# A change to a kernel

A Trainium2 kernel in raw Bass. Each change is traced through the code before it is run; then its result is given, and at the end why.

## The inputs

From the reference program:

~~~python
kernel_name = 'mk_macaron_d1_jaxref_r8_83ef56'
~~~

The reference program's inputs, by name, type and shape:

~~~text
L0_attn_x: float32 [8, 512, 128]
L0_attn_wq: float32 [128, 128]
L0_attn_bq: float32 [128]
L0_attn_wk: float32 [128, 128]
L0_attn_bk: float32 [128]
L0_attn_wv: float32 [128, 128]
L0_attn_bv: float32 [128]
L0_attn_wo: float32 [128, 128]
L0_attn_bo: float32 [128]
L0_attn_gamma: float32 [128]
L0_attn_beta: float32 [128]
L0_ffn_router_w: float32 [64, 128]
L0_ffn_w_gate: float32 [64, 128, 96]
L0_ffn_w_up: float32 [64, 128, 96]
L0_ffn_w_down: float32 [64, 96, 128]
L0_ffn_ws_gate_up: float32 [128, 192]
L0_ffn_ws_down: float32 [96, 128]
~~~

## The kernel

This version passes the check below. Parts that the changes do not touch are left out, as marked.

~~~python
from contextlib import ExitStack
import concourse.bass as bass
from concourse import mybir
F32 = mybir.dt.float32
BF16 = mybir.dt.bfloat16
U32 = mybir.dt.uint32
I32 = mybir.dt.int32
ALU = mybir.AluOpType
ACT = mybir.ActivationFunctionType
X = mybir.AxisListType.X
P = 128
def macaron_kernel(nc, x_in, wq, bq, wk, bk, wv, bv, wo, bo, gamma, beta,
                   router_w, w_gate, w_up, w_down, ws_gate_up, ws_down, out):
    B, S, D = x_in.shape
    T = B * S
    NT = T // P
    E, _, F = w_gate.shape
    K8, C = 8, 64
# ... lines 19 to 26 stand in the diff
    NH = P // HS
    NPART = 3
    NR = NPART * NPART * HD
    MR = P - 2
    BT = 4
    NB = T // BT
    SCALE = float(HD) ** -0.5
    LN_EPS = 1e-5
# ... lines 35 to 47 stand in the diff
        def sem(name):
            return ctx.enter_context(nc.semaphore(name))
        def wait(eng, s, value):
            if isinstance(s, Event):
                s, value = s.sem, value + s.base
            if isinstance(value, int) and value <= 0:
                return
            eng.wait_ge(s, value)
        def wait_each(eng, *waits):
            ready, taken = [], []
            for s, value in waits:
                if isinstance(s, Event):
                    s, value = s.sem, value + s.base
                if not isinstance(value, int):
                    count = eng.alloc_register()
# ... lines 63 to 72 left out
        def wait_apart(eng, *waits):
            wait_each(eng, (s_cst, 1), *waits)
        x_sb = sb("x_sb", [P, NT, D])
        z_sb = sb("z_sb", [P, NT * D])
        xT_all = z_sb[:]
        wg_sb = sb("wg_sb", [P, E, F])
        wu_sb = sb("wu_sb", [P, E, F])
        wd_sb = sb("wd_sb", [F, E, D])
        wsgu_sb = sb("wsgu_sb", [P, 2 * F])
        wsd_sb = sb("wsd_sb", [F, D])
        rw_sb = sb("rw_sb", [E, D])
# ... lines 84 to 94 stand in the diff
        xn_sb = sb("xn_sb", [P, 2, GT, D])
        arena = sb("arena", [P, AW])
        used = [0]
        def carve(words, start=None):
            if start is not None:
                used[0] = start
            a = used[0]
            used[0] += words
            assert used[0] <= AW, used[0]
            return arena[:, a:a + words]
# ... lines 105 to 111 left out
        lists = carve(2 * NT * E)
        key = lists[:, 0:NT * E // 2].bitcast(BF16)
        KT = lists[:, NT * E:NT * E + NB // 2]
        candidates = lists[0:E, NT * E // 2:NT * E // 2 + BT * C]
        small = lists[0:E, NT * E + NB // 2:NT * E + NB // 2 + (3 + BT) * C]
        block_top = small[:, 0:C]
        block_bits, block_key = [small[:, i * C:(i + 1) * C].bitcast(I32) for i in (1, 2)]
        block_bit = [small[:, (3 + b) * C:(4 + b) * C].bitcast(I32) for b in range(BT)]
        cand = carve(C)
        merged = carve(2 * C)
# ... lines 122 to 137 stand in the diff
        k_st = [carve(QC // 2).bitcast(BF16) for i in range(NBUF)]
# ... lines 139 to 148 stand in the diff
        res_r = [carve(2 * P) for _ in range(2)]
        part_r = [carve(3 * P).bitcast(BF16) for _ in range(2)]
        ctx_r = [carve(H * HS) for _ in range(2)]
        num_r = [carve(P) for _ in range(2)]
        den2_r = [carve(P) for _ in range(2)]
        cT_r = [carve(P) for _ in range(2)]
        mx_r = [carve(NH * 4) for _ in range(2)]
        mhl_r = [carve(NH * 4).bitcast(BF16) for _ in range(2)]
# ... lines 157 to 170 left out
        rstdz = sb("rstdz", [P, NT])
        negm = sb("negm", [P, NT])
        psum = ctx.enter_context(nc.psum_tensor("psum", [P, 8 * 512], F32))
        bank = [psum[:, i * 512:(i + 1) * 512] for i in range(8)]
        s_x = [sem(f"x_loaded{c}") for c in range(4)]
        s_wr = sem("router_loaded")
        s_wsh = sem("shared_loaded")
# ... lines 178 to 202 stand in the diff
        class Event:
            def __init__(self, name, p):
                self.sem, self.base = ffn_sems[name], p * totals[name]
        class Ffn:
            def __init__(self, p):
# ... lines 208 to 220 left out
                self.rnd = n("list_step")
                self.slp = n("slots_transposed")
                self.idx = n("indices_ready")
                self.shp, self.shs, self.shh = n("shared_up_in_psum"), n("shared_silu"), n("shared_hidden")
                self.shc = n("shared_up_copied")
                self.sho, self.shy, self.shx = n("shared_out_in_psum"), n("shared_out_copied"), n("shared_added")
                self.gat = [n(f"gathered{i}") for i in range(NGB)]
# ... lines 228 to 243 stand in the diff
        a_zb = sem("a_residual_ready")
        a_xb = sem("a_x_plus_beta")
        a_use = sem("a_misc_written")
# ... lines 247 to 275 left out
        def _(sp):
            for c in range(4):
                part = slice(c * NT // 4, (c + 1) * NT // 4)
                sp.dma_start(x_sb[:, part, :], x_rows.rearrange("(i p) d -> p i d", p=P)[:, part, :]).then_inc(s_x[c], 16)
# ... lines 280 to 290 stand in the diff
                sp.dma_start(wqk_raw[:, i * D:(i + 1) * D], w).then_inc(s_watt, 16)
                sp.dma_start(bqk_sb[:, i:i + 1], b.rearrange("(j d o) -> d j o", d=HD, o=1), allow_slow_non_contiguous=True).then_inc(s_watt, 16)
            for jj in range(4):
                sp.dma_start(bv_sb[jj * 32:(jj + 1) * 32, :].rearrange("p (k d) -> p k d", k=4),
                             bv.rearrange("(o k jj d) -> jj o k d", o=1, k=4, jj=4)[jj].to_broadcast([32, 4, HD]))\
# ... lines 296 to 302 stand in the diff
                    wait(sp, f.xn, g + 1)
                    sp.dma_start(rows[:, bass.ds(g * GT, GT), 0:D], xn_sb[:, r, :, :]).then_inc(f.xns[r].sem, 16)
                def store_w(g, r):
                    wait(sp, f.w, g + 1)
                    sp.dma_start(rows[:, bass.ds(g * GT, GT), D:XW], w_r[r].rearrange("p (i e) -> p i e", i=GT))\
                      .then_inc(f.ws[r].sem, 16)
# ... lines 309 to 347 stand in the diff
                    sp.dma_start(q_st[r][MR:P, :], mT_r[r % 2]).then_inc(a_mrow[r], 16)
                def stack_store(t, r):
                    sp.wait_ge(a_parts, t + 1)
                    sp.dma_start(parts_dram[r].rearrange("g c p s -> p (g c) s"),
                                 part_r[r % 2].rearrange("p (c s) -> p c s", s=HS)).then_inc(a_pst, 16)
                def stack_load(t, r):
                    wait_each(sp, (a_ST, 16 * (t - 3)), (a_pst, 16 * t + 16))
                    parts = parts_dram[r].rearrange("g c (d j) s -> (c d) g (j s)", d=HD)
                    for b in range(NPART):
                        first = b * NPART * HD
                        sp.dma_start(q_st[r][first:first + NPART * HD, :], parts[0:NPART * HD]).then_inc(a_stk[r], 16)
# ... lines 359 to 361 left out
                        if b:
                            sp.dma_start(k_st[r][first + kept:first + NPART * HD, :],
                                         parts[NPART * HD:(NPART + b) * HD]).then_inc(a_stk[r], 16)
# ... lines 365 to 367 left out
                def ctx_load(t, r):
                    wait_each(sp, (a_use, use("o", t - 2) + 1 if not isinstance(t, int) or t >= 2 else 0),
                              (a_cst, 16 * t + 16))
                    for k, dst in enumerate((num_r, den2_r)):
                        src = ctx_dram[r].rearrange("(g x) c -> g (x c)", g=NH)[:, k * HD * 512:(k + 1) * HD * 512]
                        sp.dma_start(dst[r % 2].rearrange("p (g s) -> p g s", g=NH),
                                     src.rearrange("g (p s) -> p g s", s=HS)).then_inc(a_cd[r % 2], 16)
# ... lines 375 to 381 left out
                def step(n, r, end=NT):
# ... lines 383 to 390 left out
                        stack_store(n + 4, r)
                    if mid or n >= 1:
# ... lines 393 to 399 stand in the diff
                for n in range(NT - NBUF, NT):
                    step(n, n % NBUF)
                ctx_store(NT - 1, (NT - 1) % NBUF)
                ctx_load(NT - 1, (NT - 1) % NBUF)
            ffn(ffns[0])
            attention()
# ... lines 406 to 412 stand in the diff
            for t in (ident, identb):
                pool.affine_select(out=t[:], in_=t[:], compare_op=ALU.not_equal, fill=1.0, base=0,
                                   pattern=[[-1, P]], channel_multiplier=1).then_inc(s_cst, 1)
            f32 = dict(allow_small_or_imprecise_dtypes=True)
            pool.memset(weight_of[:], 0.0).then_inc(s_blk1, 1)
            for b in range(BT):
                pool.wait_ge(s_blk1, b + 1)
                pool.affine_select(out=weight_of[:], in_=weight_of[:], compare_op=ALU.not_equal, fill=float(2 ** b), base=-b,
                                   pattern=[[-BT, P // BT]], channel_multiplier=1).then_inc(s_blk1, 1)
            pool.wait_ge(s_blk1, BT + 1)
            for half in range(2):
                if half:
                    pool.wait_ge(s_blk, half)
# ... lines 426 to 437 stand in the diff
                    wait(pool, f.xns[r], 16 * ((g - r) // 2) if isinstance(g, int) else 8 * (g - r))
                    wait(pool, f.xtp, g - 1)
                    pool.tensor_tensor(xn, x_sb[:, bass.ds(g * GT, GT), :],
                                       mv[:, bass.ds(g * GT, GT), 0:1].to_broadcast([P, GT, D]),
                                       ALU.subtract).then_inc(f.cen.sem, 1)
# ... lines 443 to 449 stand in the diff
                with pool.Fori(1, NG // 2) as i:
                    for r in range(2):
                        normalise(2 * i + r, r)
                def shared_mul(g, r):
                    wait(pool, f.shx, g - 1)
# ... lines 455 to 457 left out
                    pool.tensor_tensor(shh[r][0:F, :], shs[r][0:F, :], shu[r][0:F, :], ALU.mult).then_inc(f.shh.sem, 1)
                def shared_add(g, r):
                    wait(pool, f.shh, g + 2 if not isinstance(g, int) or g + 2 < NG else NG)
                    wait(pool, f.shy, g + 1)
                    xs = x_sb[:, bass.ds(g * GT, GT), :]
                    pool.tensor_tensor(xs, xs, shy[r].rearrange("p (i d) -> p i d", i=GT), ALU.add).then_inc(f.shx.sem, 1)
# ... lines 464 to 466 left out
                with pool.Fori(1, NG // 2) as i:
# ... lines 468 to 470 left out
                shared_add(NG - 1, 1)
                wait(pool, f.shx, NG)
                wait(pool, f.idx, 1)
# ... lines 474 to 480 stand in the diff
                                            in_offset=bass.IndirectOffsetOnAxis(ap=gidx[:, k:k + 1], axis=0),
                                            ).then_inc(f.gat[k % NGB].sem, 16)
# ... lines 483 to 516 stand in the diff
                pool.memset(v_all, 0.0).then_inc(s_vst, 1)
                pool.wait_ge(s_vst, 1)
                pool.memset(v_all.rearrange("p (a c) -> p a c", c=32)[:, :, HD:2 * HD], 1.0).then_inc(s_vini, 1)
                pool.wait_ge(s_vini, 2)
            def center(t, r):
                xt = x_sb[:, bass.ds(t, 1), :].rearrange("p a d -> p (a d)")
                wait(pool, a_rs, 1 if isinstance(t, int) else 0)
                wait(pool, a_use, use("x", t - 2) + 1 if not isinstance(t, int) or t >= 2 else 0)
# ... lines 525 to 530 left out
                pool.tensor_tensor(z_sb[:, bass.ds(t * P, P)], xn_r[r % 2], bo_sb[:], ALU.add).then_inc(a_zb, 1)
                pool.tensor_tensor(xt, xt, beta_sb[:], ALU.add).then_inc(a_xb, 1)
# ... lines 533 to 566 left out
        def _(dve):
# ... lines 568 to 579 left out
            def v_copy(t, r):
# ... lines 581 to 583 left out
                dve.tensor_tensor(v_r[r][:, :, :, 0:HD], bank[7][:, 0:P].rearrange("p (g k c) -> p g k c", g=NH, k=4),
                                  b, ALU.add).then_inc(a_read, 1)
            def ffn(f):
                variance(0, NT, f.stat, f.aggr, f.ve)
                inverse_std(0, NT, 1, f.sd, f.rs)
                def route(g, r):
# ... lines 590 to 595 left out
                    dve.tensor_reduce(m_r[r], lg, X, ALU.max).then_inc(f.mx.sem, 1)
# ... lines 597 to 607 left out
                    dve.tensor_scalar(kk[:, bass.ds(g * GT, GT), :], d, 0.5, None, ALU.is_gt).then_inc(f.key.sem, 1)
                    dve.scalar_tensor_tensor(out=e_r[r], in0=d_r[r], scalar=0.5, in1=e_r[r],
                                             op0=ALU.is_gt, op1=ALU.mult).then_inc(f.es.sem, 1)
                    wait(dve, f.es, g + 1)
                    dve.tensor_reduce(den_r[r], e, X, ALU.add).then_inc(f.den.sem, 1)
                    wait(dve, f.den, g + 1)
                    dve.reciprocal(den_r[r], den_r[r]).then_inc(f.rden.sem, 1)
                    wait(dve, f.rden, g + 1)
                    wait(dve, f.ws[r], 16 * ((g - r) // 2) if isinstance(g, int) else 8 * (g - r))
# ... lines 617 to 623 stand in the diff
                    for r in range(2):
                        route(2 * i + r, r)
                step = [0]
                def link(ins):
# ... lines 628 to 635 stand in the diff
                dve.wait_ge(s_blk, 2)
                wait(dve, f.ktp, 1)
                link(dve.scalar_tensor_tensor(out=KT, in0=bank[7][:], scalar=1.0, in1=block_base[:], op0=ALU.min, op1=ALU.mult))
                link(dve.tensor_tensor(KT, KT, bank[7][:], ALU.add))
                top_list(cand, KT)
                link(dve.tensor_copy(merged[0:E, 0:C], cand[0:E, :]))
                link(dve.tensor_copy(merged[0:E, C:2 * C], cand[E:2 * E, :]))
# ... lines 643 to 646 left out
                for b in range(BT):
                    dve.tensor_scalar(block_bit[b], block_bits, b, 1, ALU.logical_shift_right, ALU.bitwise_and)\
                       .then_inc(f.rnd.sem, 1)
                step[0] += BT
                wait(dve, f.rnd, step[0])
                for b in range(BT):
                    dve.scalar_tensor_tensor(out=candidates[:, b * C:(b + 1) * C], in0=block_key, scalar=float(b),
# ... lines 654 to 716 stand in the diff
                for i in range(2):
# ... lines 718 to 724 stand in the diff
                    if g == 1:
                        inverse_std(0, GT, 1, a_sd, a_rs)
# ... lines 727 to 730 left out
            def attention():
                variance(GT, NT, a_stat, a_aggr, a_ve)
                inverse_std(GT, NT, 2, a_sd, a_rs)
                def row_max(t, r, p):
                    dve.wait_ge(a_S, 8 * t + (p + 1))
                    src = psum[:, (p % 2) * 1024:(p % 2) * 1024 + 1024].rearrange("p (a k) -> p a k", a=2)
                    dve.tensor_reduce(mx_r[r % 2][:, 2 * p:2 * p + 2], src, X, ALU.max).then_inc(a_mx, 1)
                def max_high(t, r):
                    dve.wait_ge(a_mx, 8 * t + 8)
                    dve.tensor_copy(mhl_r[r % 2][:, 0:4 * NH], mx_r[r % 2]).then_inc(a_hi, 1)
# ... lines 741 to 744 left out
                def ctx_div(t, r):
# ... lines 746 to 748 left out
                    wait(dve, a_use, use("o", t - 2) + 1 if not isinstance(t, int) or t >= 2 else 0)
                    dve.tensor_tensor(cT_r[r % 2], num_r[r % 2], den2_r[r % 2], ALU.mult).then_inc(a_ct, 1)
                def z_add(t):
# ... lines 752 to 754 left out
                    dve.tensor_tensor(z, bank[7][:, 0:P], z, ALU.add).then_inc(a_read, 1)
# ... lines 756 to 806 left out
                for g in range(NG):
                    z = z_sb[:, g * GT * P:(g + 1) * GT * P].rearrange("p (i d) -> p i d", i=GT)
                    xs = x_sb[:, g * GT:(g + 1) * GT, :]
# ... lines 810 to 824 left out
        def _(act):
# ... lines 826 to 829 left out
            def ffn(f):
                wait(act, f.ve, 1)
                act.activation(rstd[:], rstd[:], ACT.Sqrt).then_inc(f.sd.sem, 1)
                def route(g, r):
                    wait(act, f.xtp, g + 1)
                    wait(act, f.lg, g - 1)
                    act.activation(xT_r[r], bank[r][:], ACT.Copy).then_inc(f.xts.sem, 1)
                    act.activation(xT_all[:, bass.ds(g * (GT * P), GT * P)], bank[r][:], ACT.Copy).then_inc(f.xts.sem, 1)
# ... lines 838 to 845 left out
                def shared_up(g, r):
# ... lines 847 to 849 left out
                    act.activation(shu[r][0:F, :], bank[2 + r][0:F, :], ACT.Copy).then_inc(f.shc.sem, 1)
                def shared_out(g, r):
                    wait(act, f.sho, g + 1)
                    wait(act, f.shx, g - 1)
                    act.activation(shy[r], bank[4 + r][:], ACT.Copy, scale=0.5).then_inc(f.shy.sem, 1)
# ... lines 855 to 857 left out
                with act.Fori(1, NG // 2) as i:
                    for r in range(2):
# ... lines 860 to 865 stand in the diff
                    wait(act, f.gu, q - 1)
                    act.activation(gT[r], bank[r][:, 0:2 * P], ACT.Copy).then_inc(f.gts.sem, 1)
# ... lines 868 to 873 stand in the diff
                    act.activation(rstd[:, first:last], rstd[:, first:last], ACT.Sqrt).then_inc(a_sd, 1)
                std(0, GT, 1)
                def xT_copy(t, r):
                    act.wait_ge(a_use, use("x", t) + 1)
                    act.activation(xTt_r[r % 2], bank[7][:, 0:P], ACT.Copy).then_inc(a_read, 1)
                def qk_copy(t, r):
                    act.wait_ge(a_use, use("q", t) + 1)
                    wait(act, a_parts, t - 1)
                    for i in range(2):
                        ins = act.activation(qk_r[r % 2][:, i * P:(i + 1) * P], bank[7][:, i * P:(i + 1) * P],
                                             ACT.Identity, bias=bqk_sb[:, i:i + 1])
                    ins.then_inc(a_read, 1)
                def max_copy(t, r):
# ... lines 887 to 889 left out
                    act.activation(mT_r[r % 2], bank[7][0:32, 0:P // 2].bitcast(BF16), ACT.Copy).then_inc(a_read, 1)
                def ctx_copy(t, r):
# ... lines 892 to 894 left out
                    act.activation(ctx_r[r % 2], bank[6][:, :], ACT.Copy).then_inc(a_cx, 1)
                def step(n, r, end=NT):
                    mid = not isinstance(n, int)
                    for tau in range(16):
# ... lines 899 to 902 left out
                        act.activation(p_r[tau % NPB], bank[4 + tau % 2][:, :], ACT.Exp, scale=SCALE).then_inc(a_P, 1)
# ... lines 904 to 935 left out
        def _(pe):
            def ffn(f):
                def route(g, r):
                    wait(pe, f.xn, g + 1)
                    wait(pe, f.xts, 2 * (g - 1))
                    for j in range(GT):
                        ins = pe.transpose(bank[r][:, j * P:(j + 1) * P], xn_sb[:, r, j, :], ident[:])
# ... lines 943 to 945 left out
                    for j in range(GT):
                        ins = pe.matmul(bank[2 + r][:, j * E:(j + 1) * E], xT_r[r][:, j * P:(j + 1) * P], rwT[:],
# ... lines 948 to 955 left out
                for u in range(NT // 2):
                    if u % 4 == 0:
                        wait(pe, f.key, (2 * u + 8) // GT)
                    ins = pe.matmul(bank[7][:, u * (P // BT):(u + 1) * (P // BT)], key[:, u * P:(u + 1) * P], weight_of[:],
                                    start=True, stop=True)
                ins.then_inc(f.ktp.sem, 1)
# ... lines 962 to 968 left out
                def down(g, r):
                    wait(pe, f.shh, g + 1)
                    wait(pe, f.shy, g - 1)
                    for j in range(GT):
                        ins = pe.matmul(bank[4 + r][:, j * D:(j + 1) * D], shh[r][0:F, j * P:(j + 1) * P], wsd_sb[:],
                                        start=True, stop=True)
                    ins.then_inc(f.sho.sem, 1)
                wait(pe, f.xts, 2 * NG)
# ... lines 977 to 979 left out
                with pe.Fori(1, NG // 2) as i:
                    up(2 * i, 0)
                    down(2 * i - 1, 1)
# ... lines 983 to 989 stand in the diff
                    r = q % 2
                    wait(pe, f.gts, q - 1)
                    for j in range(2):
                        k = 2 * q + j
                        wait(pe, f.gat[k % NGB], 16 * (k // NGB + 1))
                        ins = pe.transpose(bank[r][:, j * P:(j + 1) * P], gat[k % NGB][:, 0:D], ident[:])
                    ins.then_inc(f.gtp.sem, 1)
                def down_e(q):
                    r = q % 2
                    wait(pe, f.hid, q + 1)
                    wait(pe, f.ys, 4 * (q - 1))
                    for j in range(2):
                        for half in range(2):
                            e = 4 * q + 2 * j + half
                            rows = slice(half * C, (half + 1) * C)
                            ins = pe.matmul(bank[4 + r][rows, j * D:(j + 1) * D],
# ... lines 1006 to 1013 stand in the diff
                    wait(pe, f.gts, q + 1)
                    wait(pe, f.hid, q - 1)
                    for w, off in ((wg_sb, 0), (wu_sb, 4 * C)):
                        for m in range(4):
                            ins = pe.matmul(bank[2 + r][0:F, off + m * C:off + (m + 1) * C], w[:, 4 * q + m, :],
                                            gT[r][:, m * C:(m + 1) * C], start=True, stop=True)
                    ins.then_inc(f.gu.sem, 1)
                    if q + 1 < NP2 // 2:
# ... lines 1022 to 1028 stand in the diff
            pe.wait_ge(s_rws, 1)
            def attention():
                def misc(kind, t):
                    i = use(kind, t)
# ... lines 1033 to 1037 left out
                def qk(t, r):
                    misc("q", t)
                    for i in range(2):
                        ins = pe.matmul(bank[7][:, i * P:(i + 1) * P], wqk_sb[:, i * D:(i + 1) * D], xTt_r[r % 2],
                                        start=True, stop=True)
                    ins.then_inc(a_use, 1)
                def v(t, r):
                    misc("v", t)
                    for g in range(NH):
                        for jj in range(4):
                            ins = pe.matmul(bank[7][jj * 32:(jj + 1) * 32, g * 32:(g + 1) * 32],
# ... lines 1049 to 1051 left out
                    ins.then_inc(a_use, 1)
# ... lines 1053 to 1060 left out
                def scores(t, r, tau):
# ... lines 1062 to 1066 left out
                    rows = slice(0, MR)
                    ins = pe.matmul(bank[tau % 4][:, :], heads(q_st[r], rows, g)[:, qt * P:(qt + 1) * P],
# ... lines 1069 to 1071 left out
                def scores_t(t, r, tau):
# ... lines 1073 to 1076 left out
                    rows = slice(0, P)
# ... lines 1078 to 1080 left out
                def pv(t, r, kt):
# ... lines 1082 to 1085 left out
                    for g in range(NH):
                        ins = pe.matmul(bank[6][32 * g:32 * g + 32, :], v_r[r][:, g, kt, :], p_r[(4 * kt + g) % NPB],
                                        start=(kt == 0), stop=(kt == 3), tile_position=(0, 32 * g))
                    ins.then_inc(a_PV, 1)
                def step(n, r, end=NT):
                    mid = not isinstance(n, int)
                    at = lambda k: (r + k) % NBUF
                    for tau in range(16):
# ... lines 1094 to 1106 left out
                        if tau == 3 and (mid or n >= 1):
                            pv(n - 1, at(-1), 3)
# ... lines 1109 to 1115 stand in the diff
                    if t < 3:
                        v(t, t)
                for t in range(3):
# ... lines 1119 to 1156 left out
~~~

## The check

Each version is built for the chip and then run in the instruction-level simulator with its race detector on. The run must end, and the outputs must be finite and agree with the reference within bounds. A version can fail by a data race, a semaphore race, a deadlock, NaN or inf, wrong values, a read of memory that it has not written, or a refusal by the build. The simulator fills memory that was never written with NaN and refuses most reads of bytes that still belong to an earlier tile.

## Change 1, to the kernel above

~~~diff
--- before.py
+++ after.py
@@ -19,8 +19,7 @@
     NP2 = E // 2
     GT = 4
     NG = NT // GT
-    NACC = 4
-    ACC = T + C
+    NQ = E // 4
     XW = D + E
     H, HD = 16, 8
     HS = S // H
@@ -35,13 +34,14 @@
     NBUF = 4
     NPB = 8
     AW = 19072
-    assert 2 * NACC == NPB and NH * HS == P and C * 2 == P and T % (P * GT) == 0
+    assert NH * HS == P and C * 2 == P and T % (P * GT) == 0
     x_rows = x_in.rearrange("b s d -> (b s) d")
     out_rows = out.rearrange("b s d -> (b s) d")
     xw_dram = [nc.dram_tensor(f"dispatch_rows{p}", [T, XW], F32, kind="Internal").ap() for p in range(2)]
     parts_dram = nc.dram_tensor("qk_parts", [4, NH, 2 * NPART, P, HS], BF16, kind="Internal").ap()
     ctx_dram = nc.dram_tensor("ctx", [4, P, 512], F32, kind="Internal").ap()
-    acc_dram = [nc.dram_tensor(f"routed_sums{p}", [NACC * ACC, D], F32, kind="Internal").ap() for p in range(2)]
+    acc_dram = [nc.dram_tensor(f"sums{p}", [T + 2 * P, D], F32, kind="Internal").ap() for p in range(2)]
+    list_dram = [nc.dram_tensor(f"lists{p}", [E, C], F32, kind="Internal").ap() for p in range(2)]
     with ExitStack() as ctx:
         def sb(name, shape, dt=F32):
             return ctx.enter_context(nc.sbuf_tensor(name, shape, dt))
@@ -84,11 +84,14 @@
         rwT = sb("rwT", [P, E])
         ident = sb("ident", [P, P])
         identb = sb("identb", [P, P], BF16)
-        zeros = sb("zeros", [P, 10 * D])
         weight_of = sb("weight_of", [P, P // BT], BF16)
         block_base = sb("block_base", [P, NB // 2])
-        slot_c = sb("slot_c", [P, 1])
-        acc_off = sb("acc_off", [P, NP2])
+        spare = sb("spare", [P, 2])
+        again = [sb(f"again{i}", [P, 2]) for i in range(2)]
+        row_f = [sb(f"row_f{i}", [P, 4]) for i in range(2)]
+        sidx = sb("sidx", [P, NP2], U32)
+        sums_sb = sb("sums_sb", [P, 4 * D])
+        sum_r = [sums_sb[:, i * 2 * D:(i + 1) * 2 * D] for i in range(2)]
         stats = sb("stats", [P, NT, 6])
         mv = sb("mv", [P, NT, 2])
         rstd = sb("rstd", [P, NT])
@@ -122,16 +125,14 @@
         slots = carve(C)
         kc = carve(NP2)
         tokf = carve(NP2)
-        emp = carve(NP2)
         gidx = carve(NP2).bitcast(U32)
-        sidx = carve(NP2).bitcast(U32)
         NGB = 16
         gat = [carve(XW) for _ in range(NGB)]
         gT = [carve(2 * P) for _ in range(2)]
         sil = [carve(4 * C) for _ in range(2)]
         hid = [carve(4 * C) for _ in range(2)]
-        NYB = 4
-        y_r = [carve(D) for _ in range(NYB)]
+        y_r = [carve(2 * D) for _ in range(2)]
+        same = [carve(3 * P) for _ in range(2)]
         shh = [carve(GT * P) for _ in range(2)]
         QC = H * P
         q_st = [carve(QC // 2, 0 if i == 0 else None).bitcast(BF16) for i in range(NBUF)]
@@ -139,10 +140,10 @@
         p_r = [carve(H * HS) for _ in range(NPB)]
         v_all = carve(NBUF * NH * 4 * 32)
         v_r = [v_all[:, i * NH * 128:(i + 1) * NH * 128].rearrange("p (g k c) -> p g k c", g=NH, k=4) for i in range(NBUF)]
-        acc_r = p_r
+        list_row = lists
         shs = [xT_r[0], xT_r[1]]
-        shu = [acc_r[0], acc_r[1]]
-        shy = [acc_r[2], acc_r[3]]
+        shu = [p_r[0], p_r[1]]
+        shy = [p_r[2], p_r[3]]
         xn_r = [carve(P) for _ in range(2)]
         xTt_r = [carve(P) for _ in range(2)]
         qk_r = [carve(2 * P) for _ in range(2)]
@@ -178,25 +179,28 @@
         s_wexp = sem("experts_loaded")
         s_cst = sem("constants_ready")
         s_cst1 = sem("constants_step")
-        s_zero = sem("zeros_ready")
         s_blk = sem("block_constants_ready")
         s_blk1 = sem("block_constants_step")
         s_rwp = sem("router_transposed")
         s_rws = sem("router_copied")
-        s_acc0 = [sem(f"sums_zeroed{p}") for p in range(2)]
+        s_again = sem("again_cleared")
         s_out = sem("out_stored")
         totals = dict(stats_done=NT, var_ready=NT, eps_added=1, std_ready=1, rstd_ready=1,
                       xn_ready=NG, xT_in_psum=NG, xT_copied=2 * NG, logits_in_psum=NG, row_max=NG, shifted_logits=NT,
                       top8_found=NT, top8_marked=NT, keys_ready=NG, exp_ready=NG, masked_exp=NG, exp_sum=NG,
-                      exp_recip=NG, weights_ready=NG, keys_transposed=1, list_step=65,
+                      exp_recip=NG, weights_ready=NG, keys_transposed=1, list_step=61,
                       slots_transposed=1, indices_ready=1, shared_up_in_psum=NG, shared_up_copied=NG, shared_silu=NG, shared_hidden=NG,
                       shared_out_in_psum=NG, shared_out_copied=NG, shared_added=NG, x_centered=NG, slotsT_in_psum=NP2 // 2, slotsT_copied=NP2 // 2,
                       gate_up_in_psum=NP2 // 2, silu_ready=NP2 // 2, hidden_ready=NP2 // 2, y_in_psum=NP2 // 2,
-                      y_weighted=2 * NP2, sums_step=2 * NG, sums_paired=NG, sums_added=NG)
+                      y_weighted=2 * NP2, pairs_matched=2 * NQ, repeats_found=3 * NQ, rows_step=2 * NQ, rows_ready=NQ, sums_in_psum=NQ,
+                      sums_copied=NQ, slots_listed=1)
         for i in range(2):
             totals[f"xn_stored{i}"] = totals[f"weights_stored{i}"] = 16 * NG // 2
-            totals[f"scattered{i}"] = 16 * NP2 // 2
-            totals[f"sums_loaded{i}"] = 16 * NACC * NG // 2
+            totals[f"base_stored{i}"] = 16 * NG // 2
+        for i in range(4):
+            totals[f"lists_loaded{i}"] = 16
+        totals["lists_stored"] = 16
+        totals["scattered"] = 16 * NP2
         for i in range(NGB):
             totals[f"gathered{i}"] = 16 * NP2 // NGB
         ffn_sems = {name: sem(name) for name in totals}
@@ -228,16 +232,20 @@
                 self.gtp, self.gts = n("slotsT_in_psum"), n("slotsT_copied")
                 self.gu, self.sil, self.hid = n("gate_up_in_psum"), n("silu_ready"), n("hidden_ready")
                 self.y, self.ys = n("y_in_psum"), n("y_weighted")
-                self.sca = [n(f"scattered{i}") for i in range(2)]
-                self.accl = [n(f"sums_loaded{i}") for i in range(2)]
-                self.pair = n("sums_paired")
-                self.add, self.acca = n("sums_step"), n("sums_added")
+                self.eq, self.dup = n("pairs_matched"), n("repeats_found")
+                self.rst, self.row = n("rows_step"), n("rows_ready")
+                self.sm, self.smc = n("sums_in_psum"), n("sums_copied")
+                self.lst, self.lsd = n("slots_listed"), n("lists_stored")
+                self.lrow = [n(f"lists_loaded{i}") for i in range(4)]
+                self.base = [n(f"base_stored{i}") for i in range(2)]
+                self.sca = n("scattered")
         ffns = [Ffn(0), Ffn(1)]
         s_watt = sem("att_weights_loaded")
         s_wqk = sem("wqk_permuted")
         s_vini = sem("v_ring_filled")
         s_kini = sem("k_stacks_filled")
         s_vst = sem("v_ring_step")
+        s_xl = [sem(f"x_reloaded{g}") for g in range(NG)]
         a_xc = sem("a_x_centered")
         a_stat, a_aggr, a_ve, a_sd, a_rs = sem("a_stats"), sem("a_var"), sem("a_eps"), sem("a_std"), sem("a_rstd")
         a_xn = sem("a_xn_ready")
@@ -280,11 +288,6 @@
             sp.dma_start(rw_sb[:], router_w).then_inc(s_wr, 16)
             sp.dma_start(wsgu_sb[:], ws_gate_up).then_inc(s_wsh, 16)
             sp.dma_start(wsd_sb[:], ws_down).then_inc(s_wsh, 16)
-            sp.wait_ge(s_zero, 1)
-            def zero_sums(p, part=0, parts=1):
-                z = acc_dram[p].rearrange("(c p r) d -> c p (r d)", p=P, r=10)
-                for c in range(part, z.shape[0], parts):
-                    sp.dma_start(z[c], zeros[:]).then_inc(s_acc0[p], 16)
             sp.dma_start(wv_sb[:], wv).then_inc(s_watt, 16)
             sp.dma_start(wo_sb[:], wo.rearrange("(j d) n -> d j n", d=HD)).then_inc(s_watt, 16)
             for i, (w, b) in enumerate(((wq, bq), (wk, bk))):
@@ -296,7 +299,6 @@
                   .then_inc(s_watt, 16)
             for t, b in ((bo_sb, bo), (gamma_sb, gamma), (beta_sb, beta)):
                 sp.dma_start(t[:], b.rearrange("(o c) -> o c", o=1).to_broadcast([P, D])).then_inc(s_watt, 16)
-            zero_sums(0, 0, 3)
             def ffn(f):
                 rows = xw_dram[f.p].rearrange("(i p) c -> p i c", p=P)
                 def store(g, r):
@@ -309,39 +311,36 @@
                 store(0, 0)
                 store(1, 1)
                 store_w(0, 0)
-                if f.p == 0:
-                    zero_sums(0, 1, 3)
                 with sp.Fori(1, NG // 2) as i:
                     for r in range(2):
                         store(2 * i + r, r)
                         store_w(2 * i + (r - 1), 1 - r)
                 store_w(NG - 1, 1)
+                def store_base(g, r):
+                    wait(sp, f.shx, g + 1)
+                    sp.dma_start(acc_dram[f.p][0:T, :].rearrange("(i p) d -> p i d", p=P)[:, bass.ds(g * GT, GT), :],
+                                 x_sb[:, bass.ds(g * GT, GT), :]).then_inc(f.base[r].sem, 16)
+                for g in range(NG):
+                    store_base(g, g % 2)
+                wait(sp, f.lst, 1)
+                sp.dma_start(list_dram[f.p], slots[0:E, :]).then_inc(f.lsd.sem, 16)
+                wait(sp, f.lsd, 16)
+                for c in range(NQ // 4):
+                    part = slice(c * 4 * 2 * P, (c + 1) * 4 * 2 * P)
+                    sp.dma_start(list_row[:, part], list_dram[f.p].rearrange("(o e) c -> o (e c)", o=1)[:, part].to_broadcast([P, 8 * P]))\
+                      .then_inc(f.lrow[c].sem, 16)
+                wait(sp, f.sca, 16 * NP2)
                 if f.p == 0:
-                    zero_sums(0, 2, 3)
-                wait(sp, f.shx, NG)
-                wait(sp, f.sca[0], 16 * (NP2 // 2))
-                wait(sp, f.sca[1], 16 * (NP2 // 2))
-                accs = acc_dram[f.p].rearrange("(a t) d -> a t d", a=NACC)[:, 0:T, :].rearrange("a (i p) d -> a p i d", p=P)
-                def load(g, r):
-                    wait(sp, f.acca, g - 1)
-                    for a in range(NACC):
-                        sp.dma_start(acc_r[r * NACC + a].rearrange("p (i d) -> p i d", i=GT),
-                                     accs[a, :, bass.ds(g * GT, GT), :]).then_inc(f.accl[r].sem, 16)
-                def store_out(g):
-                    wait(sp, f.acca, g + 1)
-                    sp.dma_start(out_rows.rearrange("(i p) d -> p i d", p=P)[:, bass.ds(g * GT, GT), :],
-                                 x_sb[:, bass.ds(g * GT, GT), :]).then_inc(s_out, 16)
-                load(0, 0)
-                load(1, 1)
-                with sp.Fori(1, NG // 2) as i:
-                    for r in range(2):
-                        load(2 * i + r, r)
-                        if f.p == 1:
-                            store_out(2 * i + (r - 2))
-                if f.p == 1:
-                    store_out(NG - 2)
-                    store_out(NG - 1)
-                    sp.wait_ge(s_out, 16 * NG)
+                    for g in range(NG):
+                        sp.dma_start(x_sb[:, g * GT:(g + 1) * GT, :],
+                                     acc_dram[0][0:T, :].rearrange("(i p) d -> p i d", p=P)[:, g * GT:(g + 1) * GT, :])\
+                          .then_inc(s_xl[g], 16)
+                else:
+                    for c in range(4):
+                        part = slice(c * T // 4, (c + 1) * T // 4)
+                        sp.dma_start(out_rows[part, :].rearrange("(q r) d -> q (r d)", q=P),
+                                     acc_dram[1][part, :].rearrange("(q r) d -> q (r d)", q=P)).then_inc(s_out, 16)
+                    sp.wait_ge(s_out, 16 * 4)
             def attention():
                 def max_rows(t, r):
                     sp.wait_ge(a_read, use("m", t) + 1)
@@ -393,7 +392,6 @@
                         ctx_load(n - 1, (r - 1) % NBUF)
                 for n in range(NBUF):
                     step(n, n)
-                    zero_sums(1, n, NBUF)
                 with sp.Fori(1, NT // NBUF - 1) as i:
                     for r in range(NBUF):
                         step(NBUF * i + r, r)
@@ -406,7 +404,8 @@
             ffn(ffns[1])
         @block.gpsimd
         def _(pool):
-            pool.memset(zeros[:], 0.0).then_inc(s_zero, 1)
+            for i in range(2):
+                pool.memset(again[i][:], 0.0).then_inc(s_again, 1)
             pool.memset(ident[:], 0.0).then_inc(s_cst1, 1)
             pool.memset(identb[:], 0.0).then_inc(s_cst1, 1)
             pool.wait_ge(s_cst1, 2)
@@ -426,12 +425,7 @@
                 pool.iota(block_base[half * E:(half + 1) * E, :], pattern=[[-2 * (P // BT) << BT, NT // 2], [-1 << BT, P // BT]],
                           base=(NB - half * (P // BT)) << BT, channel_multiplier=0, **f32).then_inc(s_blk, 1)
             pool.wait_ge(s_blk, 2)
-            for half in range(2):
-                rows = slice(half * C, (half + 1) * C)
-                pool.wait_ge(s_cst, 2 + 2 * half)
-                pool.iota(slot_c[rows, :], pattern=[[0, 1]], base=0, channel_multiplier=1, **f32).then_inc(s_cst, 1)
-                pool.iota(acc_off[rows, :], pattern=[[0, NP2 // 2], [2 * ACC, 2]], base=half * ACC,
-                          channel_multiplier=0, **f32).then_inc(s_cst, 1)
+            pool.iota(spare[:], pattern=[[P, 2]], base=0, channel_multiplier=1, **f32).then_inc(s_cst, 1)
             def ffn(f):
                 def normalise(g, r):
                     xn = xn_sb[:, r, :, :]
@@ -443,7 +437,7 @@
                     wait(pool, f.cen, g + 1)
                     pool.tensor_tensor(xn, xn, rstd[:, bass.ds(g * GT, GT)].unsqueeze(2).to_broadcast([P, GT, D]),
                                        ALU.mult).then_inc(f.xn.sem, 1)
-                pool.wait_ge(s_cst, 6)
+                pool.wait_ge(s_cst, 3)
                 wait(pool, f.rs, 1)
                 normalise(0, 0)
                 normalise(1, 1)
@@ -474,7 +468,7 @@
                 for r in range(2):
                     wait(pool, f.xns[r], 16 * (NG // 2))
                     wait(pool, f.ws[r], 16 * (NG // 2))
-                pool.wait_ge(s_acc0[f.p], 16 * (NACC * ACC // (P * 10)))
+                    wait(pool, f.base[r], 16 * (NG // 2))
                 def gather(k):
                     wait(pool, f.ys, 4 * ((k - NGB) // 2 + 1) if k >= NGB else 0)
                     pool.indirect_dma_start(out=gat[k % NGB], out_offset=None, in_=xw_dram[f.p],
@@ -483,34 +477,29 @@
                 LEAD = 12
                 for k in range(LEAD):
                     gather(k)
-                for k in range(NP2):
-                    if k + LEAD < NP2:
-                        gather(k + LEAD)
-                    wait(pool, f.ys, 4 * (k // 2) + 2 * (k % 2) + 2)
-                    wait(pool, f.sca[k % 2], 16 * (k // 2))
-                    pool.indirect_dma_start(out=acc_dram[f.p], in_=y_r[k % NYB], in_offset=None,
-                                            out_offset=bass.IndirectOffsetOnAxis(ap=sidx[:, k:k + 1], axis=0),
-                                            compute_op=ALU.add).then_inc(f.sca[k % 2].sem, 16)
-                def pair(g, r):
-                    wait(pool, f.accl[r], 16 * NACC * ((g - r) // 2 + 1) if isinstance(g, int)
-                                 else 8 * NACC * (g - r) + 16 * NACC)
-                    a, b = acc_r[r * NACC + NACC - 2], acc_r[r * NACC + NACC - 1]
-                    pool.tensor_tensor(a, a, b, ALU.add).then_inc(f.pair.sem, 1)
+                for q in range(NQ):
+                    for k in (2 * q + LEAD, 2 * q + LEAD + 1):
+                        if k < NP2:
+                            gather(k)
+                    wait(pool, f.row, q + 1)
+                    wait(pool, f.smc, q + 1)
+                    wait(pool, f.sca, 16 * 2 * q)
+                    for j in range(2):
+                        k = 2 * q + j
+                        pool.indirect_dma_start(out=acc_dram[f.p], in_=sum_r[q % 2][:, j * D:(j + 1) * D], in_offset=None,
+                                                out_offset=bass.IndirectOffsetOnAxis(ap=sidx[:, k:k + 1], axis=0),
+                                                compute_op=ALU.add).then_inc(f.sca.sem, 16)
                 if f.p == 1:
-                    with pool.Fori(0, NG // 2) as i:
-                        for r in range(2):
-                            pair(2 * i + r, r)
                     return
                 clear_stacks()
                 pool.wait_ge(s_watt, 16 * 13)
                 for g in range(NG):
-                    pair(g, g % 2)
                     if g in (2, 4, 6):
                         center(g // 2 - 1, g // 2 - 1)
                     if g in (3, 5):
                         split(g // 2 - 1, g // 2 - 1)
             def clear_stacks():
-                wait(pool, ffns[0].ys, 2 * NP2)
+                wait(pool, ffns[0].smc, NQ)
                 for i in range(NBUF):
                     ins = pool.memset(q_st[i][:, :], 0.0)
                 ins.then_inc(s_vini, 1)
@@ -617,7 +606,7 @@
                     dve.scalar_tensor_tensor(out=w_r[r].rearrange("p (j e) -> p j e", j=GT), in0=e, scalar=0.5,
                                              in1=den_r[r].unsqueeze(2).to_broadcast([P, GT, E]),
                                              op0=ALU.mult, op1=ALU.mult).then_inc(f.w.sem, 1)
-                dve.wait_ge(s_cst, 6)
+                dve.wait_ge(s_cst, 3)
                 route(0, 0)
                 route(1, 1)
                 with dve.Fori(1, NG // 2) as i:
@@ -628,8 +617,11 @@
                     step[0] += 1
                     ins.then_inc(f.rnd.sem, 1)
                     wait(dve, f.rnd, step[0])
-                def top_list(dst, src):
+                def top_list(dst, src, done=None):
                     for c in range(0, C, 8):
+                        if done and c + 8 == C:
+                            dve.max(dst[:, c:c + 8], src).then_inc(done.sem, 1)
+                            break
                         link(dve.max(dst[:, c:c + 8], src))
                         if c + 8 < C:
                             link(dve.match_replace(src, dst[:, c:c + 8], src, 0.0))
@@ -654,63 +646,66 @@
                                              in1=block_bit[b], op0=ALU.subtract, op1=ALU.mult).then_inc(f.rnd.sem, 1)
                 step[0] += BT
                 wait(dve, f.rnd, step[0])
-                top_list(slots[0:E, :], candidates)
+                top_list(slots[0:E, :], candidates, f.lst)
                 wait(dve, f.slp, 1)
                 both = bank[6][0:C, 0:E].rearrange("c (k two) -> c k two", two=2)
                 link(dve.tensor_copy(kc[0:C, :], both[:, :, 0]))
                 link(dve.tensor_copy(kc[C:P, :], both[:, :, 1]))
                 link(dve.tensor_scalar(tokf, kc, -1.0, float(T), ALU.mult, ALU.add))
-                link(dve.tensor_scalar(gidx, tokf, float(T - 1), None, ALU.min))
-                link(dve.tensor_scalar(emp, kc, 0.0, slot_c[:, 0:1], ALU.is_equal, ALU.mult))
-                link(dve.tensor_tensor(emp, emp, acc_off[:], ALU.add))
-                dve.tensor_tensor(sidx, tokf, emp, ALU.add).then_inc(f.idx.sem, 1)
+                dve.tensor_scalar(gidx, tokf, float(T - 1), None, ALU.min).then_inc(f.idx.sem, 1)
+                def match(q):
+                    r = q % 2
+                    cols = list_row[:, q * 2 * P:(q + 1) * 2 * P]
+                    wait(dve, f.lrow[q // 4], 16)
+                    wait(dve, f.sm, q - 1)
+                    dve.tensor_scalar(same[r][:, 0:P], cols[:, 0:P], kc[:, 2 * q:2 * q + 1], None, ALU.is_equal).then_inc(f.eq.sem, 1)
+                    dve.tensor_scalar(same[r][:, P:3 * P], cols, kc[:, 2 * q + 1:2 * q + 2], None, ALU.is_equal).then_inc(f.eq.sem, 1)
+                    wait(dve, f.eq, 2 * q + 2)
+                    wait(dve, f.row, q - 1)
+                    for rows, j, first, count in ((slice(C, P), 0, 0, C), (slice(0, C), 1, P, P), (slice(C, P), 1, P, P + C)):
+                        dve.tensor_reduce(again[r][rows, j:j + 1], same[r][rows, first:first + count], X, ALU.max)\
+                           .then_inc(f.dup.sem, 1)
+                    wait(dve, f.dup, 3 * q + 3)
+                    row, spared = row_f[r][:, 0:2], row_f[r][:, 2:4]
+                    dve.scalar_tensor_tensor(out=row, in0=again[r][:], scalar=float(T), in1=tokf[:, 2 * q:2 * q + 2],
+                                             op0=ALU.mult, op1=ALU.max).then_inc(f.rst.sem, 1)
+                    wait(dve, f.rst, 2 * q + 1)
+                    dve.scalar_tensor_tensor(out=spared, in0=row, scalar=float(T), in1=spare[:],
+                                             op0=ALU.is_equal, op1=ALU.mult).then_inc(f.rst.sem, 1)
+                    wait(dve, f.rst, 2 * q + 2)
+                    dve.tensor_tensor(sidx[:, 2 * q:2 * q + 2], row, spared, ALU.add).then_inc(f.row.sem, 1)
                 def hidden(q):
                     r = q % 2
                     wait(dve, f.sil, q + 1)
                     wait(dve, f.y, q - 1)
                     dve.tensor_tensor(hid[r][0:F, :], sil[r][0:F, :], bank[2 + r][0:F, 4 * C:8 * C],
                                       ALU.mult).then_inc(f.hid.sem, 1)
+                def sum_copy(q):
+                    r = q % 2
+                    wait(dve, f.sm, q + 1)
+                    wait(dve, f.sca, 16 * 2 * (q - 1))
+                    dve.tensor_copy(sum_r[r], bank[6 + r][:, 0:2 * D]).then_inc(f.smc.sem, 1)
+                dve.wait_ge(s_again, 2)
+                match(0)
                 hidden(0)
+                match(1)
                 for q in range(NP2 // 2):
                     r = q % 2
                     if q + 1 < NP2 // 2:
                         hidden(q + 1)
-                    wait(dve, f.y, q + 1)
-                    for j in range(2):
-                        k = 2 * q + j
-                        wait(dve, f.sca[k % 2], 16 * ((k - NYB) // 2 + 1) if k >= NYB else 0)
-                        for half in range(2):
-                            rows = slice(half * C, (half + 1) * C)
-                            col = D + 2 * k + half
-                            dve.tensor_scalar(y_r[k % NYB][rows, :], bank[4 + r][rows, j * D:(j + 1) * D],
-                                              gat[k % NGB][rows, col:col + 1], None, ALU.mult).then_inc(f.ys.sem, 1)
-                def add(g, r):
-                    xs = x_sb[:, bass.ds(g * GT, GT), :]
-                    for a in range(NACC - 1):
-                        if a == 0:
-                            wait(dve, f.accl[r], 16 * NACC * ((g - r) // 2 + 1) if isinstance(g, int)
-                                        else 8 * NACC * (g - r) + 16 * NACC)
-                        else:
-                            wait(dve, f.add, 2 * g + a)
-                        if a == NACC - 2:
-                            wait(dve, f.pair, g + 1)
-                        src = acc_r[r * NACC + a].rearrange("p (i d) -> p i d", i=GT)
-                        ins = dve.tensor_tensor(xs, xs, src, ALU.add)
-                        ins.then_inc((f.add if a < NACC - 2 else f.acca).sem, 1)
+                    sum_copy(q)
+                    if q + 2 < NQ:
+                        match(q + 2)
                 def next_stats(g):
-                    wait(dve, f.acca, g + 1)
+                    dve.wait_ge(s_xl[g], 16)
                     for j in range(GT):
                         dve.bn_stats(stats[:, bass.ds(g * GT + j, 1), :].rearrange("p a c -> p (a c)"),
                                      x_sb[:, bass.ds(g * GT + j, 1), :].rearrange("p a d -> p (a d)")).then_inc(a_stat, 1)
                 if f.p == 1:
-                    with dve.Fori(0, NG // 2) as i:
-                        for r in range(2):
-                            add(2 * i + r, r)
                     return
                 for i in range(NBUF):
                     if i == 2:
-                        wait(dve, f.sca[0], 16 * (NP2 // 2))
-                        wait(dve, f.sca[1], 16 * (NP2 // 2))
+                        wait(dve, f.sca, 16 * NP2)
                     ins = dve.memset(k_st[i][:, :], -1.0)
                 ins.then_inc(s_kini, 1)
                 dve.wait_ge(s_watt, 16 * 13)
@@ -718,7 +713,6 @@
                     dve.tensor_copy(wqk_sb[:, i * D:(i + 1) * D].rearrange("k (d j) -> k d j", d=HD),
                                     wqk_raw[:, i * D:(i + 1) * D].rearrange("k (j d) -> k d j", d=HD)).then_inc(s_wqk, 1)
                 for g in range(NG):
-                    add(g, g % 2)
                     next_stats(g)
                     if g == 0:
                         variance(0, GT, a_stat, a_aggr, a_ve)
@@ -860,6 +854,17 @@
                         shared_up(2 * i + r, r)
                         shared_out(2 * i + (r - 1), 1 - r)
                 shared_out(NG - 1, 1)
+                def weigh(q):
+                    r = q % 2
+                    wait(act, f.y, q + 1)
+                    wait(act, f.sm, q - 1)
+                    for j in range(2):
+                        k = 2 * q + j
+                        for half in range(2):
+                            rows = slice(half * C, (half + 1) * C)
+                            col = D + 2 * k + half
+                            act.activation(y_r[r][rows, j * D:(j + 1) * D], bank[4 + r][rows, j * D:(j + 1) * D], ACT.Copy,
+                                           scale=gat[k % NGB][rows, col:col + 1]).then_inc(f.ys.sem, 1)
                 for q in range(NP2 // 2):
                     r = q % 2
                     wait(act, f.gtp, q + 1)
@@ -868,6 +873,9 @@
                     wait(act, f.gu, q + 1)
                     wait(act, f.hid, q - 1)
                     act.activation(sil[r][0:F, :], bank[2 + r][0:F, 0:4 * C], ACT.Silu).then_inc(f.sil.sem, 1)
+                    if q:
+                        weigh(q - 1)
+                weigh(NQ - 1)
             def attention():
                 def std(first, last, count):
                     act.wait_ge(a_ve, count)
@@ -983,7 +991,7 @@
                     up(2 * i + 1, 1)
                     down(2 * i, 0)
                 down(NG - 1, 1)
-                wait(pe, f.rnd, 59)
+                wait(pe, f.lst, 1)
                 pe.transpose(bank[6][0:C, 0:E], slots[0:E, :], ident[0:E, 0:E]).then_inc(f.slp.sem, 1)
                 pe.wait_ge(s_wexp, 48)
                 def slots_t(q):
@@ -1006,8 +1014,19 @@
                                             hid[r][0:F, (2 * j + half) * C:(2 * j + half + 1) * C], wd_sb[:, e, :],
                                             start=True, stop=True)
                     ins.then_inc(f.y.sem, 1)
+                def sums(q):
+                    r = q % 2
+                    a, b = same[r][:, 0:P], same[r][:, P:3 * P]
+                    wait(pe, f.eq, 2 * q + 2)
+                    wait(pe, f.ys, 4 * q + 4)
+                    wait(pe, f.smc, q - 1)
+                    pe.matmul(bank[6 + r][:, 0:D], a, y_r[r][:, 0:D], start=True, stop=False)
+                    pe.matmul(bank[6 + r][:, 0:D], b[:, 0:P], y_r[r][:, D:2 * D], start=False, stop=True)
+                    pe.matmul(bank[6 + r][:, D:2 * D], b[:, P:2 * P], y_r[r][:, D:2 * D], start=True, stop=True)\
+                      .then_inc(f.sm.sem, 1)
                 wait(pe, f.shc, NG)
                 wait(pe, f.shy, NG)
+                wait(pe, f.idx, 1)
                 slots_t(0)
                 for q in range(NP2 // 2):
                     r = q % 2
@@ -1022,7 +1041,11 @@
                         slots_t(q + 1)
                     if q:
                         down_e(q - 1)
+                    if q > 1:
+                        sums(q - 2)
                 down_e(NP2 // 2 - 1)
+                sums(NQ - 2)
+                sums(NQ - 1)
             pe.wait_ge(s_cst, 2)
             pe.wait_ge(s_wr, 16)
             pe.transpose(bank[0][:, 0:E], rw_sb[:], ident[0:E, 0:E]).then_inc(s_rwp, 1)
@@ -1109,7 +1132,7 @@
                         if tau % 4 == 3 and tau > 3:
                             pv(n, r, tau // 4 - 1)
                 pe.wait_ge(s_wqk, 2)
-                wait(pe, ffns[0].ys, 2 * NP2)
+                wait(pe, ffns[0].smc, NQ)
                 def prep(t):
                     xT(t, t)
                     qk(t, t)
~~~

### Trace

1. The hunks in order.
- Constants: `NACC`, `ACC` go, `NQ = E // 4` comes.
- DRAM: `acc_dram` becomes `[T + 2 * P, D]`; `list_dram` `[E, C]` is new.
- SBUF: `zeros`, `slot_c`, `acc_off` go; `spare`, `again`, `row_f`, `sidx`, `sums_sb` come outside the arena.
- Arena: `emp` and `sidx` go, `y_r` becomes two of 2*D, `same` (2 x 384 words) is new; `list_row = lists`; `shu`, `shy` stay on `p_r[0..3]`.
- Semaphores: `s_zero`, `s_acc0` go; `s_again`, `s_xl` and the list, base, match, row and sum events come; `list_step` is 61.
- SP: `zero_sums` goes; base store, list store and broadcast, reload of `x_sb` or DRAM copy to `out`.
- Pool: one iota on `s_cst`; scatters in pairs; `pair` goes.
- DVE: `match`, `sum_copy` replace `add`. ACT: `weigh`. PE: `sums` in banks 6 and 7; waits on `f.lst`, `f.idx`, `smc`.

2. Sizes. `bank[7]` holds NT/2 blocks of 32 columns against `block_base` of NB/2, which gives NT=32, T=4096, NB=1024. `merged[0:E]` from `cand[E:2 * E]` gives E=64. So NP2=32, NQ=16, NG=8, D=128. `lists` is 2*32*64 = 4096 words; four loads of 1024 fill it exactly.

3. Counters. Was 61 right? The old PE wait 59 covered every link through the final list. The last `max` now increments `f.lst`, leaving 58; two `kc` copies and `tokf` make 61. `s_cst` gets two affine selects and one iota, 3, as the waits say. `eq` 32, `dup` 48, `rst` 32, `row` 16, `sca` 512 all match the totals, so the p=1 bases hold.

4. Dropping `pool.wait_ge(s_cst, 2 + 2 * half)` lets the iota increment follow the selects unwaited. Can it meet PE's wait for 2 early? The skill page on PSUM calls the GpSimdE queue strict FIFO, and Pool has since waited on `s_blk` 2, raised by later Pool instructions. No fault is shown here.

5. Reuse of `lists`. Its last reader is the `max` over `candidates`, which raises `f.lst`. SP waits `f.lst`, stores `slots[0:E, :]`, waits `f.lsd` 16, then broadcasts. DVE waits `f.lrow[q // 4]` at 16, one semaphore per load. Closed.

6. Row numbers. For q=0, `cols` holds experts 0 to 3, 64 slots each. `again[64:128,0]` looks at expert 0, `again[0:64,1]` at experts 0 and 1, `again[64:128,1]` at experts 0 to 2. `again[0:64,0]` stays at Pool's zero, awaited by `dve.wait_ge(s_again, 2)`. Each token keeps one real row among the 256 slots. A repeat or empty slot has `row` = T, and `spare[p,j]` = p+128j moves it to T..T+255. The two scatters of one q have unique rows, and those of q+1 wait `f.sca` 32(q+1). The additions cannot lose one another.

7. Sums. `same[c,i]` is one where list entry i equals slot c. The first group adds both slot columns into experts 4q, 4q+1; the second adds column 1 into experts 4q+2, 4q+3, and tokens also in column 0 are repeats there. The second `start=True` clears bits in the same bank, but the first group has already ended. The values are right.

8. Ring trips. q=0: `sums(0)` waits `eq` 2, `ys` 4. q=7: `weigh(7)` waits `sm` 6, so `sums(5)` has left `y_r[1]`; `match(7)` waits the same for `same[1]`; `sum_copy(7)` waits `sca` 192, freeing `sum_r[1]` from scatter 5. q=15: `sums(15)` waits `smc` 14, so bank 7 is copied from q=13. The Copy activation takes its scale from a [64,1] pointer, which the skill page on ScalarE allows.

9. Is there a cycle? `sum_copy(q)` needs `sums(q)` in PE trip q+2. That trip needs `hid` through `hidden(q+1)`, which DVE issues before `sum_copy(q)`; it also needs `gts(q+2)`, after `weigh(q)`, which needs `down_e(q)` from PE trip q+1. Gathers reach 2q+13 before Pool blocks on `smc` q+1, and PE by then needs no more than k=2q+7. No cycle.

10. Banks 6 and 7. `f.idx` follows the `kc` reads of bank 6, and bank 7's keys are consumed before `f.lst`. Attention waits `smc` NQ before bank 7. Pool's arena clears also wait `smc`; `sidx` and `sums_sb`, still read by scatters then, are outside the arena. `gat` overlapping `shy` is held by `wait(pool, f.shx, NG)`.

11. `x_sb` reload. The base stores precede the scatters through `wait(pool, f.base[r], 64)`, and SP waits `sca` 512 before the reload. `next_stats(g)` waits `s_xl[g]`. Closed. Zeros gives back 5120 B per partition and the new tensors take less, so space falls.

12. Who writes rows T..T+255 of `acc_dram` before the first accumulate? The only base write is `acc_dram[f.p][0:T, :]`. The removed `zero_sums` covered all 13 chunks of 1280 rows, 16640 in total, spare rows included. Nothing printed in its place touches T to T+2P.

13. Are those rows reached? `compute_op=ALU.add` reads its destination, as the Trainium skill's DMA page states: the accumulate reads its destination and writes it later. Any token in two of the four experts of one q sends a slot there. With 64 slots in each of 64 experts, eight experts per token and lists filled from the earliest tokens, repeats are practically certain in the first trips. A repeated slot 70 in column 0 reads row 4096+70, never written and NaN-filled. The sum there is NaN. It stays there: reload and output copy take `0:T` only.

14. Forecast. Values in rows 0..T-1 should agree, and no race or cycle was found. The one fault is the accumulate into unwritten spare rows, expected in the first scatters with repeats; a read of unwritten memory is a failure by the check. The doubt is whether the simulator flags the destination read of an accumulating DMA in DRAM, since the NaN never reaches the output. The forecast is a failure on that read.

Verdict before the run: it reads memory that it has not written, or goes out of bounds (chance of passing: 42 in 100).

### Result

The version passed the check. It also gave the right result on a Trainium2 chip.

## Why change 1 passed

A near version failed with a data race:

~~~text
RaceCondition: Single-core race (core 0)
WRITE(arena) without proper synchronization with prior op READ(arena) that updates scattered to 496, but this WRITE only waited on scattered >= 480. The prior op is SDMA packets on SWDGE queue 0 (qPoolDynamic) engines 0,1,2,3,4,5,6,7,8,9,10,11,12,13,14,15 (#62 on engine 0).
Prior Instruction I-1035 :  PL DMACopy out=[dt.float32@sums0_set:[[128, 4352], [1, 128]]] in=[dt.float32@arena_set+13232:[[19072, 128], [1, 128]], dt.uint32@sidx_set+30:[[32, 128], [1, 1]], R[Pool_last_index_1033]] queue=qPoolDynamic mode=Copy oob_is_err=True cce_op=AluOpType.add single_packet=False ant_dge_precooked=False  update:S[scattered]+=16
[cut]
~~~

From that version to this one:

~~~diff
--- before.py
+++ after.py
@@ -91,4 +91,6 @@
         row_f = [sb(f"row_f{i}", [P, 4]) for i in range(2)]
         sidx = sb("sidx", [P, NP2], U32)
+        sums_sb = sb("sums_sb", [P, 4 * D])
+        sum_r = [sums_sb[:, i * 2 * D:(i + 1) * 2 * D] for i in range(2)]
         stats = sb("stats", [P, NT, 6])
         mv = sb("mv", [P, NT, 2])
@@ -132,5 +134,4 @@
         y_r = [carve(2 * D) for _ in range(2)]
         same = [carve(3 * P) for _ in range(2)]
-        sum_r = [carve(2 * D) for _ in range(2)]
         shh = [carve(GT * P) for _ in range(2)]
         QC = H * P
~~~

The delicate place is the lifetime of the scatter sources. `clear_stacks` waits only `wait(pool, ffns[0].smc, NQ)`: the sums have been copied to `sum_r`, but the last scatters may still be reading them. Pool's highest `scattered` wait by then is `16 * 2 * q` = 480 at q=15. The version holds because `sums_sb` and `sidx` are separate `sb` tensors that attention never overlays.

The near version carved `sum_r` from the arena. Its message names the scatter with `sidx_set+30` (k=30, q=15, reaching 496), reading `arena_set+13232`, and a write that waited only for 480. The write is not named. With `q_st` restarting at word 0, two 4096-word stacks and a 4096-word `p_r`, `v_all` spans 12288 to 14336, so `pool.memset(v_all, 0.0)` is the likely writer. Hunks 1 and 2 move `sum_r` out of that range.

The deciding rule, from the message and the DMA page: a compute instruction may overwrite a DMA's source only once that DMA is known to have finished reading it, which its full completion count shows, here 512 for both last scatters. SP and DVE do wait `16 * NP2`, for the reload and for `k_st[2]` onward.

The spare rows receive accumulates, but the reload and the output copy take `0:T` only.

The trace in hindsight. Step 10 reached the real risk and closed it: "`sidx` and `sums_sb`, still read by scatters then, are outside the arena". The forecast in step 14 went wrong, building on steps 12 and 13. That nothing printed writes rows T to T+255 before the first accumulate is correct, and so is that repeats land there. What the forecast assumed, though step 14 named it as a doubt, was that an accumulating DMA's read of its DRAM destination counts as a failing read. The run passed, so the simulator did not refuse that read here. Step 13's own finding pointed the other way: each scatter touches only rows named by `sidx`, and `acc_dram[0][0:T, :]` and `acc_dram[1][part, :]` never take a spare row, so no NaN in them can reach an output.

Step 4 rested on the queue being strict FIFO and on the `s_blk` wait. Its closing also needs each Q7 core working through its instructions in order, and an instruction completing only when all eight cores are done, as the GPSIMD page says.

To carry over. When a DMA source buffer is placed in memory that a later phase overlays, check that every overlaying compute write comes only once that DMA is known to have finished reading, as its full count shows, not just after the buffer's producer. For float32 DRAM scratch rows of an accumulating DMA that are never initialised, check whether anything reads them back before calling them a fault.
